# A change to a kernel

A Trainium2 kernel in Tile for eight cores. Each change is traced through the code before it is run; then its result is given, and at the end why.

## The inputs

From the reference program:

~~~python
kernel_name = 'mk_seq_preln_d1_jaxref_r8_76c04f'
_drawn_inputs = setup_float32
def setup_float32(seed: int=0):
    np.random.seed(seed)
    _w = jnp.asarray
    def _L0_attn_setup():
        import jax, jax.numpy as jnp
        import numpy as np
        D_MODEL = 128
        H = 16
        DH = D_MODEL // H
        WIN = 7
        PAD = WIN // 2
        B, L = (2, 512)
        key = jax.random.key(0)
        ks = jax.random.split(key, 12)
        s = lambda k, shape: jax.random.normal(k, shape, dtype=jnp.float32) * 0.02
        return {'x': jax.random.normal(ks[0], (B, L, D_MODEL), dtype=jnp.float32), 'wq': s(ks[1], (D_MODEL, D_MODEL)), 'wk': s(ks[2], (D_MODEL, D_MODEL)), 'wv': s(ks[3], (D_MODEL, D_MODEL)), 'wo': s(ks[4], (D_MODEL, D_MODEL)), 'bo': s(ks[5], (D_MODEL,)), 'cw1': s(ks[6], (H, 32, 1)), 'cb1': s(ks[7], (H, 32)), 'cw2': s(ks[8], (H, 32, 32)), 'cb2': s(ks[9], (H, 32)), 'cw3': s(ks[10], (H, 1, 32)), 'cb3': s(ks[11], (H, 1))}
    _L0_attn_in = _L0_attn_setup()
    def _L0_ffn_setup():
        import jax, jax.numpy as jnp
        import numpy as np
        HIDDEN = 128
        FFN = 512
        NUM_EXPERTS = 8
        TOP_K = 2
        BATCH, SEQ = (2, 256)
        key = jax.random.key(0)
        ks = jax.random.split(key, 6)
        s_h = 1.0 / np.sqrt(HIDDEN)
        s_f = 1.0 / np.sqrt(FFN)
        return {'hidden_states': jax.random.normal(ks[0], (BATCH, SEQ, HIDDEN), jnp.float32), 'gate_w': jax.random.uniform(ks[1], (HIDDEN, NUM_EXPERTS), jnp.float32, -s_h, s_h), 'gate_b': jax.random.uniform(ks[2], (NUM_EXPERTS,), jnp.float32, -s_h, s_h), 'w1': jax.random.uniform(ks[3], (NUM_EXPERTS, HIDDEN, FFN), jnp.float32, -s_h, s_h), 'w3': jax.random.uniform(ks[4], (NUM_EXPERTS, HIDDEN, FFN), jnp.float32, -s_h, s_h), 'w2': jax.random.uniform(ks[5], (NUM_EXPERTS, FFN, HIDDEN), jnp.float32, -s_f, s_f)}
    _L0_ffn_in = _L0_ffn_setup()
    _d = {'L0_attn_x': _L0_attn_in['x'], 'L0_attn_wq': _L0_attn_in['wq'], 'L0_attn_wk': _L0_attn_in['wk'], 'L0_attn_wv': _L0_attn_in['wv'], 'L0_attn_wo': _L0_attn_in['wo'], 'L0_attn_bo': _L0_attn_in['bo'], 'L0_attn_cw1': _L0_attn_in['cw1'], 'L0_attn_cb1': _L0_attn_in['cb1'], 'L0_attn_cw2': _L0_attn_in['cw2'], 'L0_attn_cb2': _L0_attn_in['cb2'], 'L0_attn_cw3': _L0_attn_in['cw3'], 'L0_attn_cb3': _L0_attn_in['cb3'], 'L0_ffn_gate_w': _L0_ffn_in['gate_w'], 'L0_ffn_gate_b': _L0_ffn_in['gate_b'], 'L0_ffn_w1': _L0_ffn_in['w1'], 'L0_ffn_w3': _L0_ffn_in['w3'], 'L0_ffn_w2': _L0_ffn_in['w2']}
    _x0 = _d['L0_attn_x']
    _d['L0_attn_x'] = jax.random.normal(jax.random.fold_in(jax.random.key(0), 1), (4, 1024, 128), dtype=_x0.dtype)
    del _x0
    return _d
def setup_float32(seed=0):
    import zlib
    import numpy as np
    out = dict(_drawn_inputs(seed))
    spreads = {}
    factors = {'L0_attn_wq': 8.0,
     'L0_attn_wk': 8.0,
     'L0_attn_wv': 2.694,
     'L0_attn_cw1': 64.0,
     'L0_attn_cb1': 64.0,
     'L0_attn_cw2': 64.0,
     'L0_attn_cb2': 64.0,
     'L0_attn_cw3': 64.0,
     'L0_ffn_gate_b': 3.245,
     'L0_attn_cb3': 8.0}
    for name, (base, spread) in spreads.items():
        noise = np.random.default_rng([zlib.crc32(name.encode()), seed]).standard_normal(out[name].shape)
        drawn = base * np.exp(spread * noise) if base else spread * noise
        out[name] = jnp.asarray(drawn.astype(out[name].dtype))
    for name, factor in factors.items():
        out[name] = (out[name] * factor).astype(out[name].dtype)
    return out
def setup_inputs():
    return {k: jnp.asarray(v).astype(jnp.bfloat16) for k, v in setup_float32(0).items()}
~~~

## The kernel

This version passes the check below.

~~~python
from concourse import mybir
import concourse.bass as bass
from concourse.ap import AP
from concourse.libnrt import CoreAddress, get_dma_mask_from_physical, logical_to_physical_core_id
F32 = mybir.dt.float32
BF = mybir.dt.bfloat16
U32 = mybir.dt.uint32
ALU = mybir.AluOpType
ACTF = mybir.ActivationFunctionType
AX = mybir.AxisListType
ET = mybir.EngineType
P = 128
D = 128
H = 16
W = 7
T = 512
NE = 8
FF = 512
EPS = 1e-5
def input_shard_spec():
    return {"L0_attn_x": (("core_a", "core_b"), None, None)}
def win(tile_ap, start, n):
    base = tile_ap[:, start:start + n]
    return AP(base.tensor, base.offset, [list(base.ap[0]), [1, W], [1, n]])
def bc(ap, axis, n):
    a = ap.unsqueeze(axis)
    s = list(a.shape)
    s[axis] = n
    return a.to_broadcast(s)
def kernel(tc, ins, outs):
    nc = tc.nc
    out = outs[0]
    I = {k.replace("L0_attn_", "").replace("L0_ffn_", "f_"): v[(slice(None),) * len(v.shape)] for k, v in ins.items()}
    x = I["x"]
    V, S, G, PE, SP = nc.vector, nc.scalar, nc.gpsimd, nc.tensor, nc.sync
    from contextlib import ExitStack
    with ExitStack() as es:
        cst = es.enter_context(tc.sbuf_pool(name="cst", bufs=1))
        wk = es.enter_context(tc.sbuf_pool(name="wk", bufs=2))
        hp = es.enter_context(tc.sbuf_pool(name="hp", bufs=4))
        ps = es.enter_context(tc.tile_pool(name="ps", bufs=1, space=bass.MemoryType.PSUM))
        def sb(shape, dt, name):
            return cst.tile(shape, dt, name=name)
        def bank(b, shape, dt=F32):
            return ps.tile(shape, dt, name="bank%d" % b, tag="bank%d" % b)
        xs = [sb([P, 2, 2, D], BF, "xs%d" % c) for c in range(2)]
        xr = x[0].rearrange("(h c p j) d -> c p h (j d)", h=2, p=P, c=2)
        xh = sb([6, D], BF, "xh")
        wn = sb([P, 4, D], BF, "wn")
        cw2s = sb([P, 4, 32], BF, "cw2s")
        cw1s = sb([P, 4], BF, "cw1s")
        cb1s = sb([P, 4], BF, "cb1s")
        cb2s = sb([P, 4], BF, "cb2s")
        cw3s = sb([P, 4], BF, "cw3s")
        cb3s = sb([1, H], BF, "cb3s")
        bob = sb([1, D], BF, "bob")
        gws = sb([P, NE], BF, "gws")
        gbs = sb([1, NE], BF, "gbs")
        w1s = sb([P, NE, FF], BF, "w1s")
        w3s = sb([P, NE, FF], BF, "w3s")
        w2s = sb([P, NE, 4, D], BF, "w2s")
        for c in range(2):
            SP.dma_start(out=xs[c][:].rearrange("p h j d -> p h (j d)"), in_=xr[c])
        for i, k in enumerate(("wq", "wk")):
            SP.dma_start(out=wn[:, i], in_=I[k][:, :])
        SP.dma_start(out=xh[:], in_=x[0, 509:515, :])
        with nc.allow_non_contiguous_dma(reason="tiny"):
            SP.dma_start(out=cw1s[:], in_=I["cw1"].rearrange("(t h) j o -> (h j) (t o)", h=4))
            SP.dma_start(out=cb1s[:], in_=I["cb1"].rearrange("(t h) j -> (h j) t", h=4))
            SP.dma_start(out=cw2s[:], in_=I["cw2"].rearrange("(t h) j i -> (h j) t i", h=4))
        SP.dma_start(out=wn[:, 2], in_=I["wv"][:, :])
        with nc.allow_non_contiguous_dma(reason="tiny"):
            SP.dma_start(out=cb2s[:], in_=I["cb2"].rearrange("(t h) j -> (h j) t", h=4))
            SP.dma_start(out=cw3s[:], in_=I["cw3"].rearrange("(t h) o i -> (h i) (t o)", h=4))
        SP.dma_start(out=cb3s[:], in_=I["cb3"].rearrange("h o -> o h"))
        SP.dma_start(out=wn[:, 3], in_=I["wo"][:, :])
        SP.dma_start(out=bob[:], in_=I["bo"].unsqueeze(0))
        SP.dma_start(out=gws[:], in_=I["f_gate_w"][:, :])
        SP.dma_start(out=gbs[:], in_=I["f_gate_b"].unsqueeze(0))
        for e0, e1 in ((0, 2), (2, 4), (4, 6), (6, 8)):
            SP.dma_start(out=w1s[:, e0:e1], in_=I["f_w1"][e0:e1].rearrange("e d f -> d e f"))
            SP.dma_start(out=w3s[:, e0:e1], in_=I["f_w3"][e0:e1].rearrange("e d f -> d e f"))
            SP.dma_start(out=w2s[:, e0:e1].rearrange("p e c d -> p e (c d)"),
                         in_=I["f_w2"][e0:e1].rearrange("e (p c) d -> p e (c d)", c=4))
        def stats(dst, src, rows=P):
            st = wk.tile([P, 6], F32, name="lnst", bufs=4)
            V.bn_stats(st[:rows], src)
            V.bn_aggr(dst, st[:rows])
        def rstd(mv, n):
            rs = wk.tile([P, n], F32, name="lnrs%d" % n)
            G.tensor_scalar(rs[:], mv[:, :, 1], EPS, 1.0, ALU.add, ALU.mult)
            G.tensor_tensor(rs[:], rs[:], mhalf[:, 0:n], ALU.pow)
            return rs
        B = {}
        def lnapply(dst, src, mv, rs):
            return V.tensor_scalar(dst, src, mv, rs, ALU.subtract, ALU.mult)
        g1 = sb([P, 4, W], F32, "g1")
        h1c = sb([P, 4, W], BF, "h1c")
        g2 = sb([P, 4, W], F32, "g2")
        h2c = sb([P, 4, W], F32, "h2c")
        warm = sb([P, 1], F32, "warm")
        cw3m = sb([P, 4, 4], BF, "cw3m")
        gm = sb([P, W, 4, 4], BF, "gm")
        cmx = sb([P, H], F32, "cmx")
        cz = sb([P, W, H], F32, "cz")
        csum = sb([P, H], F32, "csum")
        conn2 = sb([P, 2, W, H], BF, "conn2")
        wT = sb([P, 4, D], BF, "wT")
        xnT = sb([P, T + 6], BF, "xnT")
        qT = sb([P, T], BF, "qT")
        kT = sb([P, T + 6], BF, "kT")
        vT = sb([P, T + 6], BF, "vT")
        xnh = sb([6, D], BF, "xnh")
        xn1 = [sb([P, 2, D], BF, "xn1%d" % c) for c in range(2)]
        utri = sb([P, P], BF, "utri")
        io8 = sb([P, NE], F32, "io8")
        iop = sb([P, 1], F32, "iop")
        io1 = sb([P, P, 4], BF, "io1")
        every = sb([P, 8, 2, 2, D], BF, "every")
        cc = es.enter_context(tc.collective(replica_groups=[list(range(8))], shared_outs=[every[:]], sems=2))
        of = out.rearrange("b s d -> (b s) d").rearrange("(r c p j) d -> c p r (j d)", p=P, r=8, c=2)
        def p_xn1(c):
            for j in range(2):
                lnapply(xn1[c][:, j], xs[c][:, bass.ds(B["halfv"], 1), j], mv1[:, 2 * c + j, 0:1], B["rs1", c][:, j:j + 1])
        def p_pt(c, b):
            B["p", c] = bank(b, [P, 2, P], BF)
            for j in range(2):
                PE.transpose(B["p", c][:, j], xn1[c][:, j], idb[:])
        def p_xnT(c, eng):
            eng(xnT[:, 3 + c * 256:3 + (c + 1) * 256].rearrange("d (p j) -> d j p", j=2), B["p", c][:])
        def p_mm(i, c, b):
            o, n = (3 + c * 256, 256) if i == 0 else (c * 259, 259)
            B["m", i, c] = bank(b, [P, n])
            PE.matmul(B["m", i, c][:], lhsT=wT[:, i], rhs=xnT[:, o:o + n], start=True, stop=True)
        def p_ev(i, c, eng):
            o, n = (c * 256, 256) if i == 0 else (c * 259, 259)
            eng((qT, kT, vT)[i][:, o:o + n], B["m", i, c][:])
        def pair(shape, dt, name):
            return [sb(shape, dt, "%s%d" % (name, c)) for c in range(2)]
        prod, ee, u2, fw = pair([P, W, 256], BF, "prod"), pair([P, 2, W, H], BF, "ee"), pair([P, 2, 2, W * H], BF, "u2"), pair([P, 2, W, H], BF, "fw")
        mx, z, den = pair([P, 2, H], F32, "mx"), pair([P, 2, W, H], F32, "z"), pair([P, 2, H], F32, "den")
        fwT, prod2 = pair([W * H, 256], BF, "fwT"), pair([P, W, 256], BF, "prod2")
        x2, xn2, xn2T, mv2 = pair([P, 2, D], F32, "x2"), pair([P, 2, D], BF, "xn2"), pair([P, 256], BF, "xn2T"), pair([P, 2, 2], F32, "mv2")
        m8, i8, oh, sel = pair([P, 2, 8], F32, "m8"), pair([P, 2, 8], U32, "i8"), pair([P, 2, 2, NE], BF, "oh"), pair([P, 2, NE], BF, "sel")
        posm, Gt, wsl = pair([P, 2, NE], BF, "posm"), pair([P, 2, 2, P, 4], BF, "Gt"), pair([P, NE], F32, "wsl")
        dr = [es.enter_context(tc.tile_pool(name="dr%d" % c, bufs=1, space=bass.MemoryType.DRAM)).tile([P, 2 * NE], BF, name="dr%d" % c) for c in range(2)]
        owt = pair([P, 2, 2, NE], F32, "owt")
        dl, th, ww, cw = pair([P, 2], F32, "dl"), pair([P, 2], F32, "th"), pair([P, 2, 2], F32, "ww"), pair([P, 2, NE], BF, "cw")
        xg, ysb, CT, mines = pair([P, NE, P], BF, "xg"), pair([P, NE, P], BF, "ysb"), pair([P, P, 2, NE], BF, "CT"), pair([P, 2, D], BF, "mine")
        def warm_pe(n, b, N=4):
            w_ = bank(b, [P, 4, P])
            for _ in range(n):
                PE.matmul(w_[:, 0:N], lhsT=ones[:], rhs=bc(ones[:], 1, N), start=True, stop=True)
        def s_prod(c, h, eng=V):
            t = c * 256 + h[0]
            n = h[1] - h[0]
            eng.tensor_tensor(prod[c][:, :, h[0]:h[1]], bc(qT[:, t:t + n], 1, W), win(kT, t, n), ALU.mult)
        def s_sc(c, j, b):
            if j == 0:
                B["sc", c] = bank(b, [P, 2, W, H])
            for w in range(W):
                PE.matmul(B["sc", c][:, j, w], lhsT=prod[c][:, w, j * P:(j + 1) * P], rhs=hB[:], start=True, stop=True)
        def s_mx(c):
            V.tensor_reduce(mx[c][:], B["sc", c][:].rearrange("p j w h -> p j h w"), AX.X, ALU.max)
        def s_z(c):
            V.tensor_tensor(z[c][:], B["sc", c][:], bc(mx[c][:], 2, W), ALU.subtract)
        def s_ee(c):
            S.activation(ee[c][:], z[c][:], ACTF.Exp, scale=float(8.0 ** -0.5))
        def s_u2(c):
            V.tensor_tensor(u2[c][:], bc(ee[c][:].rearrange("p j w h -> p j (w h)"), 1, 2), bc(conn2[:].rearrange("p k w h -> p k (w h)"), 2, 2), ALU.mult)
        def s_den(c):
            V.tensor_reduce(den[c][:], u2[c][:, 1].rearrange("p j (w h) -> p j h w", w=W), AX.X, ALU.add)
        def s_rec(c):
            V.reciprocal(den[c][:], den[c][:])
        def s_fw(c):
            V.tensor_tensor(fw[c][:], u2[c][:, 0].rearrange("p j (w h) -> p j w h", w=W), bc(den[c][:], 2, W), ALU.mult)
        def s_pft(c, b):
            B["pft", c] = bank(b, [W * H, 2, P], BF)
            for j in range(2):
                PE.transpose(B["pft", c][:, j], fw[c][:, j].rearrange("p w h -> p (w h)"), idb[:])
        def s_fwT(c):
            S.copy(fwT[c][:], B["pft", c][:].rearrange("q j p -> q (j p)"))
        def s_pa(c, b):
            B["pa", c] = bank(b, [P, 2, D])
            for j in range(2):
                PE.matmul(B["pa", c][:, j], lhsT=idb[:], rhs=xs[c][:, bass.ds(B["halfp"], 1), j], start=(j == 0), stop=False, skip_group_check=True)
                PE.matmul(B["pa", c][:, j], lhsT=ones[0:1, :], rhs=bob[:], start=False, stop=False, skip_group_check=True)
        def s_pf(c, g, b):
            B["pf", c, g] = bank(b, [P, 2, 256])
            for w in range(2 * g, min(2 * g + 2, W)):
                PE.matmul(B["pf", c, g][:, w - 2 * g], lhsT=esel[:, w], rhs=fwT[c][:], start=True, stop=True)
        def s_fx(c, g):
            n = min(2, W - 2 * g)
            fx = hp.tile([P, 2, 256], BF, name="fx")
            S.copy(fx[:, 0:n], B["pf", c, g][:, 0:n])
            B["pf", c, g] = fx
        def s_p2(c, g, eng=V):
            n = min(2, W - 2 * g)
            eng.tensor_tensor(prod2[c][:, 2 * g:2 * g + n], B["pf", c, g][:, 0:n], win(vT, c * 256, 256)[:, 2 * g:2 * g + n], ALU.mult)
        def s_proj(c, g, last=False):
            ws = range(2 * g, min(2 * g + 2, W))
            for w in ws:
                for j in range(2):
                    PE.matmul(B["pa", c][:, j], lhsT=prod2[c][:, w].rearrange("d (p j) -> d j p", j=2)[:, j], rhs=wT[:, 3], start=False, stop=(last and w == ws[-1]), skip_group_check=True)
        def s_stats(c):
            sts = [wk.tile([P, 6], F32, name="lnst", bufs=4) for _ in range(2)]
            for j in range(2):
                V.bn_stats(sts[j][:], B["pa", c][:, j])
            for j in range(2):
                V.bn_aggr(mv2[c][:, j], sts[j][:])
        def s_rstd(c):
            B["rs", c] = rstd(mv2[c], 2)
        def s_apply(c):
            for j in range(2):
                lnapply(xn2[c][:, j], B["pa", c][:, j], mv2[c][:, j, 0:1], B["rs", c][:, j:j + 1])
        def s_x2(c):
            S.copy(x2[c][:], B["pa", c][:])
        def s_pt(c, b):
            B["pt", c] = bank(b, [P, 2, P], BF)
            for j in range(2):
                PE.transpose(B["pt", c][:, j], xn2[c][:, j], idb[:])
        def s_xn2T(c):
            S.copy(xn2T[c][:], B["pt", c][:].rearrange("d j p -> d (j p)"))
        def s_pgb(c, b):
            B["pg", c] = bank(b, [P, 2, NE])
            PE.matmul(B["pg", c][:], lhsT=ones[0:1, :], rhs=bc(gbs[:], 1, 2), start=True, stop=False, skip_group_check=True)
        def s_pg(c):
            for j in range(2):
                PE.matmul(B["pg", c][:, j], lhsT=xn2T[c][:, j * P:(j + 1) * P], rhs=gws[:], start=False, stop=True, skip_group_check=True)
        def s_top(c):
            for j in range(2):
                V.max(m8[c][:, j], B["pg", c][:, j])
            for j in range(2):
                V.max_index(i8[c][:, j], m8[c][:, j], B["pg", c][:, j])
        def s_oh(c):
            V.tensor_tensor(oh[c][:], bc(bc(io8[:], 1, 2), 1, 2), bc(i8[c][:, :, 0:2].rearrange("p j k -> p k j"), 3, NE), ALU.is_equal)
        def s_sel(c):
            V.tensor_tensor(sel[c][:], oh[c][:, 0], oh[c][:, 1], ALU.add)
        def s_pp(c, b):
            pp = B["pp", c] = bank(b, [P, 2, NE])
            for l, j, i in ((utri, 0, 0), (ones, 1, 0), (utri, 1, 1)):
                for k in range(2):
                    PE.matmul(pp[:, j], lhsT=l[:], rhs=oh[c][:, k, i], start=(i == 0 and k == 0), stop=(i == j and k == 1))
        def s_posm(c):
            V.tensor_tensor(posm[c][:], B["pp", c][:], sel[c][:], ALU.mult)
        def s_G(c, q):
            V.tensor_tensor(Gt[c][:, q], bc(io1[:], 1, 2), bc(posm[c][:, :, 4 * q:4 * q + 4], 2, P), ALU.is_equal)
        def s_dl(c):
            G.tensor_tensor(dl[c][:], m8[c][:, :, 0], m8[c][:, :, 1], ALU.subtract)
        def s_th(c):
            S.activation(th[c][:], dl[c][:], ACTF.Tanh, scale=0.5)
        def s_cw(c):
            G.tensor_scalar(ww[c][:, 0], th[c][:], 0.5, 0.5, ALU.mult, ALU.add)
            G.tensor_scalar(ww[c][:, 1], th[c][:], -0.5, 0.5, ALU.mult, ALU.add)
            G.tensor_tensor(owt[c][:], oh[c][:], bc(ww[c][:], 3, NE), ALU.mult)
            G.tensor_tensor(cw[c][:], owt[c][:, 0], owt[c][:, 1], ALU.add)
        def s_bc(c):
            SP.dma_start(out=dr[c][:], in_=posm[c][:].rearrange("p j e -> p (j e)"))
            SP.dma_start(out=CT[c][:].rearrange("s p j e -> s (p j e)"), in_=dr[c][:].rearrange("p x -> (p x)").unsqueeze(0).to_broadcast([P, P * 2 * NE]))
        def s_eq(c):
            V.tensor_scalar(CT[c][:], CT[c][:], iop[:, 0:1], None, ALU.is_equal)
        def s_wsl(c, b):
            B["wsl", c] = bank(b, [P, NE])
            for e in range(NE):
                for j in range(2):
                    PE.matmul(B["wsl", c][:, e:e + 1], lhsT=Gt[c][:, e // 4, j, :, e % 4], rhs=cw[c][:, j, e:e + 1], start=(j == 0), stop=(j == 1))
        def s_wcp(c):
            V.tensor_copy(wsl[c][:], B["wsl", c][:])
        def s_px(c, q, b):
            B["px", c, q] = bank(b, [P, P, 4])
            for j in range(2):
                PE.matmul(B["px", c, q][:], lhsT=xn2[c][:, j], rhs=Gt[c][:, q, j], start=(j == 0), stop=(j == 1))
        def s_G2(c, q, h):
            V.tensor_tensor(Gt[c][:, q, :, :, 2 * h:2 * h + 2], bc(io1[:, :, 0:2], 1, 2), bc(posm[c][:, :, 4 * q + 2 * h:4 * q + 2 * h + 2], 2, P), ALU.is_equal)
        def s_px2(c, q, h, b):
            B["px", c, q, h] = bank(b, [P, P, 2])
            for j in range(2):
                PE.matmul(B["px", c, q, h][:], lhsT=xn2[c][:, j], rhs=Gt[c][:, q, j, :, 2 * h:2 * h + 2], start=(j == 0), stop=(j == 1))
        def s_xg2(c, q, h):
            S.copy(xg[c][:, 4 * q + 2 * h:4 * q + 2 * h + 2], B["px", c, q, h][:].rearrange("d s e -> d e s"))
        def s_xg(c, q):
            S.copy(xg[c][:, 4 * q:4 * q + 4], B["px", c, q][:].rearrange("d s e -> d e s"))
        def m_p1(k):
            c, e = k // NE, k % NE
            p1 = B["p1", k] = bank(k % 2, [P, 4, P])
            for f in range(4):
                PE.matmul(p1[:, f], lhsT=w1s[:, e].rearrange("d (p c) -> d c p", c=4)[:, f], rhs=xg[c][:, e], start=True, stop=True)
        def m_p3(k):
            c, e = k // NE, k % NE
            p3 = B["p3", k] = bank(2 + k % 2, [P, 4, P])
            for f in range(4):
                PE.matmul(p3[:, f], lhsT=w3s[:, e].rearrange("d (p c) -> d c p", c=4)[:, f], rhs=xg[c][:, e], start=True, stop=True)
        def m_s1(k, parts=1):
            B["s1", k] = hp.tile([P, 4, P], BF, name="s1")
            n = 4 // parts
            for f in range(0, 4, n):
                S.activation(B["s1", k][:, f:f + n], B["p1", k][:, f:f + n], ACTF.Silu)
        def m_hh(k, parts=1):
            B["hh", k] = hp.tile([P, 4, P], BF, name="hh")
            n = 4 // parts
            for f in range(0, 4, n):
                V.tensor_tensor(B["hh", k][:, f:f + n], B["s1", k][:, f:f + n], B["p3", k][:, f:f + n], ALU.mult)
        def m_down(k, b):
            c, e = k // NE, k % NE
            if e % 4 == 0 or k >= 14:
                B["ys", k // 4] = bank(b, [P, 4, P])
            for f in range(4):
                PE.matmul(B["ys", k // 4][:, e % 4], lhsT=B["hh", k][:, f], rhs=w2s[:, e, f], start=(f == 0), stop=(f == 3))
        def s_ysb(c, e0, e1):
            for e in range(e0, e1):
                S.activation(ysb[c][:, e], B["ys", 2 * c + e0 // 4][:, e % 4], ACTF.Copy, scale=wsl[c][:, e:e + 1])
        def s_ysg(c, e0, e1):
            S.copy(ysb[c][:, e0:e1], B["ys", 2 * c + e0 // 4][:, e0 % 4:(e1 - 1) % 4 + 1])
            G.tensor_tensor(ysb[c][:, e0:e1], ysb[c][:, e0:e1], bc(wsl[c][:, e0:e1], 2, P), ALU.mult)
        def s_yp(c, b):
            B["yp", c] = bank(b, [P, 2, D])
        def s_scat(c, e0, e1):
            for e in range(e0, e1):
                for j in range(2):
                    PE.matmul(B["yp", c][:, j], lhsT=CT[c][:, :, j, e], rhs=ysb[c][:, e], start=(e == 0 and j == 0), stop=(e == NE - 1), skip_group_check=True)
        def s_mine(c):
            V.tensor_tensor(mines[c][:], B["yp", c][:], x2[c][:], ALU.add)
        ordered = dict(engines={ET.PE, ET.Activation, ET.DVE, ET.Pool})
        def send(c):
            mine = mines[c]
            for arm in tc.SwitchCoreId([ET.Pool, ET.SP], n=128):
                r = arm.logical % 8
                base = arm.logical - r
                dst = logical_to_physical_core_id(base, 0)
                if r == 0:
                    if c == 0:
                        cc.wait_entry_barrier(synchronizes=[every[:]])
                    G.tensor_copy(every[:, 0, c], mine[:])
                    tot = sum(bin(get_dma_mask_from_physical(logical_to_physical_core_id(base + q, 0), dst)).count("1") for q in range(1, 8))
                    cc.wait_inc(cc.sems[c], tot, acquire=[every[:, :, c]])
                    SP.dma_start(out=of[c], in_=every[:, :, c].rearrange("p r j d -> p r (j d)"))
                else:
                    me = logical_to_physical_core_id(arm.logical, 0)
                    pa_ = CoreAddress.from_physical(dst)
                    cc.remote_dma(every[:, r, c], mine[:], remote_sem=cc.sems[c], pid=pa_.pnc, routing_id=pa_.rid,
                                  dma_engine_mask=get_dma_mask_from_physical(me, dst))
        A_, V_ = S.copy, V.tensor_copy
        with tc.manual_schedule(**ordered):
            ones = sb([P, P], BF, "ones")
            V.memset(ones[:], 1.0)
            esel = sb([W * H, W, P], BF, "esel")
            V.memset(esel[:].rearrange("q w d -> q (w d)"), 1.0)
            halfv = B["halfv"] = V.partition_id() % 2
            hmask = sb([6, 2], F32, "hmask")
            V.memset(hmask[:], 1.0)
            G.affine_select(out=hmask[:, 0:1], in_=hmask[:, 0:1], pattern=[[0, 1]], compare_op=ALU.is_ge, fill=0.0, base=-3, channel_multiplier=1)
            G.affine_select(out=hmask[:, 1:2], in_=hmask[:, 1:2], pattern=[[0, 1]], compare_op=ALU.is_ge, fill=0.0, base=2, channel_multiplier=-1)
            idb = sb([P, P], BF, "idb")
            G.affine_select(out=idb[:], in_=ones[:], pattern=[[-1, P]], compare_op=ALU.is_equal, fill=0.0, base=0, channel_multiplier=1)
            posi = sb([P, P], mybir.dt.int32, "posi")
            G.iota(posi[:], pattern=[[1, P]], base=0, channel_multiplier=0)
            hB = sb([P, H], BF, "hB")
            m4 = sb([P, 4], BF, "m4")
            G.affine_select(out=hB[:], in_=ones[:, 0:H], pattern=[[-8, H]], compare_op=ALU.is_ge, fill=0.0, base=0, channel_multiplier=1)
            G.affine_select(out=hB[:], in_=hB[:], pattern=[[8, H]], compare_op=ALU.is_ge, fill=0.0, base=7, channel_multiplier=-1)
            G.affine_select(out=m4[:], in_=ones[:, 0:4], pattern=[[-32, 4]], compare_op=ALU.is_ge, fill=0.0, base=0, channel_multiplier=1)
            G.affine_select(out=m4[:], in_=m4[:], pattern=[[32, 4]], compare_op=ALU.is_ge, fill=0.0, base=31, channel_multiplier=-1)
            tl = sb([P, 1], F32, "tl")
            S.activation(tl[:], ones[:, 0:1], ACTF.Gelu)
            mhalf = sb([P, 5], F32, "mhalf")
            V.memset(mhalf[:], -0.5)
            pos = sb([P, W], F32, "pos")
            hI = sb([6, 6], BF, "hI")
            bd = sb([P, 4, P], BF, "bd")
            V.memset(bd[:].rearrange("p a b -> p (a b)"), 0.0)
            mv1 = sb([P, 5, 2], F32, "mv1")
            V.memset(mv1[:], 1.0)
            V.tensor_scalar(pos[:], posi[:, 0:W], 1.0 / 6.0, None, ALU.mult)
            V.tensor_scalar(hI[:], idb[0:6, 0:6], hmask[:, bass.ds(halfv, 1)], None, ALU.mult)
            warm_pe(9, 4)
            B["halfp"] = PE.partition_id() % 2
            st1 = [wk.tile([P, 6], F32, name="st1", bufs=5) for _ in range(5)]
            for j in range(2):
                V.bn_stats(st1[j][:], xs[0][:, bass.ds(halfv, 1), j])
            for j in range(2):
                V.bn_aggr(mv1[:, j], st1[j][:])
            B["rs1", 0] = rstd(mv1[:, 0:2], 2)
            for j in range(2):
                V.bn_stats(st1[2 + j][:], xs[1][:, bass.ds(halfv, 1), j])
            V.bn_stats(st1[4][0:6], xh[:])
            for j in range(2):
                V.bn_aggr(mv1[:, 2 + j], st1[2 + j][:])
            V.bn_aggr(mv1[0:6, 4], st1[4][0:6])
            B["rs1", 1] = rstd(mv1[:, 2:5], 3)
            G.tensor_tensor(cw3m[:], bc(cw3s[:], 2, 4), bc(m4[:], 1, 4), ALU.mult)
            G.affine_select(out=esel[:].rearrange("q w (h d) -> q w h d", d=8), in_=esel[:].rearrange("q w (h d) -> q w h d", d=8),
                            pattern=[[-16, W], [-1, H], [0, 8]], compare_op=ALU.is_equal, fill=0.0, base=0, channel_multiplier=1)
            pw = bank(5, [P, 3, D], BF)
            for i in range(2):
                PE.transpose(pw[:, i], wn[:, i], idb[:])
            p_xn1(0)
            V.tensor_tensor(g1[:], bc(cw1s[:], 2, W), bc(pos[:], 1, 4), ALU.mult)
            V.tensor_tensor(g1[:], g1[:], bc(cb1s[:], 2, W), ALU.add)
            A_(wT[:, 0:2], pw[:, 0:2])
            S.activation(h1c[:], g1[:], ACTF.Gelu)
            p_pt(0, 2)
            p_xnT(0, A_)
            for h in range(0, 1):
                r = slice(32 * h, 32 * h + 32)
                V.transpose(out=bd[r, :, r], in_=cw2s[r, :, :])
            lnapply(xnh[:], xh[:], mv1[0:6, 4, 0:1], B["rs1", 1][0:6, 2:3])
            pth = bank(0, [P, 6])
            PE.matmul(pth[:], lhsT=xnh[:], rhs=hI[:], start=True, stop=True)
            p_xn1(1)
            for h in range(1, 4):
                r = slice(32 * h, 32 * h + 32)
                V.transpose(out=bd[r, :, r], in_=cw2s[r, :, :])
            A_(xnT[:, 0:3], pth[:, 0:3])
            A_(xnT[:, T + 3:T + 6], pth[:, 3:6])
            p_mm(0, 0, 6)
            p_mm(1, 0, 7)
            p_pt(1, 3)
            warm_pe(1, 4, 2)
            p_ev(0, 0, A_)
            p_xnT(1, A_)
            p_ev(1, 0, V_)
            pc2 = bank(0, [P, 4, W])
            for t in range(4):
                PE.matmul(pc2[:, t], lhsT=bd[:, t], rhs=h1c[:, t], start=True, stop=True)
            V.tensor_tensor(g2[:], pc2[:], bc(cb2s[:], 2, W), ALU.add)
            S.activation(h2c[:], g2[:], ACTF.Gelu)
            p_mm(1, 1, 2)
            p_ev(1, 1, A_)
            p_mm(0, 1, 1)
            warm_pe(2, 4, 2)
            s_prod(0, (0, 128))
            p_ev(0, 1, A_)
            S.activation(warm[:], h2c[:, 0, 0:1], ACTF.Exp)
            pwo = bank(0, [P, 2, D], BF)
            for i in range(2):
                PE.transpose(pwo[:, i], wn[:, 2 + i], idb[:])
            warm_pe(2, 7, 2)
            V.tensor_tensor(gm[:], bc(h2c[:].rearrange("p t w -> p w t"), 3, 4), bc(cw3m[:], 1, W), ALU.mult)
            s_sc(0, 0, 4)
            pc3 = bank(5, [P, W, H])
            PE.matmul(pc3[:], lhsT=ones[:], rhs=gm[:].rearrange("p w t h -> p (w t h)"), start=True, stop=False)
            PE.matmul(pc3[:], lhsT=ones[0:1, :], rhs=bc(cb3s[:], 1, W), start=False, stop=True)
            s_prod(0, (128, 256))
            warm_pe(1, 3, 2)
            s_sc(0, 1, 4)
            warm_pe(4, 3)
            V.tensor_reduce(cmx[:], pc3[:].rearrange("p w h -> p h w"), AX.X, ALU.max)
            V.tensor_tensor(cz[:], pc3[:], bc(cmx[:], 1, W), ALU.subtract)
            s_mx(0)
            S.activation(conn2[:, 0], cz[:], ACTF.Exp)
            A_(wT[:, 2:4], pwo[:])
            s_prod(1, (0, 128), G)
            s_prod(1, (128, 256), G)
            p_mm(2, 0, 3)
            p_mm(2, 1, 6)
            s_pa(0, 7)
            warm_pe(4, 5)
            s_sc(1, 0, 6)
            s_sc(1, 1, 6)
            s_z(0)
            s_ee(0)
            p_ev(2, 0, A_)
            p_ev(2, 1, A_)
            V.tensor_reduce(csum[:], conn2[:, 0].rearrange("p w h -> p h w"), AX.X, ALU.add)
            V.scalar_tensor_tensor(conn2[:, 1], bc(csum[:], 1, W), 1e-9, conn2[:, 0], ALU.mult, ALU.add)
            G.affine_select(out=utri[:], in_=ones[:], pattern=[[1, P]], compare_op=ALU.is_ge, fill=0.0, base=0, channel_multiplier=-1)
            G.tensor_copy(io8[:], posi[:, 0:NE])
            G.iota(iop[:], pattern=[[0, 1]], base=1, channel_multiplier=1, allow_small_or_imprecise_dtypes=True)
            G.iota(io1[:], pattern=[[1, P], [0, 4]], base=1, channel_multiplier=0, allow_small_or_imprecise_dtypes=True)
            s_u2(0)
            s_den(0)
            s_rec(0)
            s_fw(0)
            s_pft(0, 5)
            warm_pe(2, 0, 2)
            s_fwT(0)
            s_mx(1)
            s_z(1)
            s_ee(1)
            for g, b in enumerate((0, 2, 1, 3)):
                s_pf(0, g, b)
            s_fx(0, 1)
            s_p2(0, 0)
            s_p2(0, 3)
            s_fx(0, 2)
            s_p2(0, 1)
            s_proj(0, 0)
            s_proj(0, 3, False)
            s_p2(0, 2)
            s_u2(1)
            s_proj(0, 1)
            s_proj(0, 2, True)
            S.activation(warm[:], ee[1][:, 0, 0, 0:1], ACTF.Silu)
            s_den(1)
            s_rec(1)
            s_pa(1, 6)
            warm_pe(5, 3, 2)
            s_stats(0)
            s_rstd(0)
            s_fw(1)
            s_pft(1, 4)
            s_fwT(1)
            s_pgb(0, 0)
            warm_pe(4, 3, 2)
            s_apply(0)
            s_pt(0, 5)
            s_xn2T(0)
            s_pf(1, 0, 2)
            s_fx(1, 0)
            s_pg(0)
            s_pf(1, 1, 3)
            s_p2(1, 0, G)
            s_fx(1, 1)
            s_p2(1, 1, G)
            s_top(0)
            s_oh(0)
            s_pf(1, 2, 2)
            warm_pe(2, 4, 2)
            s_pf(1, 3, 3)
            s_pp(0, 1)
            s_sel(0)
            s_fx(1, 2)
            s_fx(1, 3)
            s_x2(0)
            s_dl(0)
            warm_pe(3, 0, 2)
            s_posm(0)
            s_bc(0)
            s_G2(0, 0, 0)
            s_px2(0, 0, 0, 4)
            s_xg2(0, 0, 0)
            s_G2(0, 0, 1)
            s_px2(0, 0, 1, 5)
            s_xg2(0, 0, 1)
            s_G(0, 1)
            s_proj(1, 0)
            s_px(0, 1, 7)
            s_p2(1, 2)
            s_p2(1, 3)
            s_proj(1, 1)
            m_p1(0)
            s_proj(1, 2, False)
            s_proj(1, 3, True)
            m_p3(0)
            m_s1(0)
            s_stats(1)
            s_rstd(1)
            m_hh(0)
            for k in range(1, 14):
                m_p1(k)
                if k == 5:
                    s_wsl(0, 6)
                if k == 7:
                    s_px(1, 0, 7)
                if k == 8:
                    s_wsl(1, 7)
                if k == 9:
                    s_px(1, 1, 6)
                if k == 10:
                    s_yp(0, 7)
                    s_scat(0, 0, 4)
                if k == 12:
                    s_scat(0, 4, 8)
                m_p3(k)
                if k == 4:
                    s_xn2T(1)
                    s_pg(1)
                if k == 5:
                    s_pp(1, 7)
                if k >= 2:
                    m_down(k - 2, (4, 5, 4, 5)[(k - 2) // 4])
                if k == 2:
                    s_apply(1)
                if k == 3:
                    s_pgb(1, 5)
                    s_pt(1, 7)
                if k == 4:
                    s_top(1)
                    s_oh(1)
                    s_dl(1)
                if k == 5:
                    s_sel(1)
                    s_posm(1)
                    s_bc(1)
                    s_G(1, 0)
                if k == 6:
                    s_wcp(0)
                if k == 7:
                    s_xg(1, 0)
                    s_G(1, 1)
                if k == 8:
                    s_wcp(1)
                if k == 9:
                    s_eq(0)
                if k == 11:
                    s_xg(1, 1)
                    s_eq(1)
                if k == 13:
                    s_mine(0)
                m_s1(k)
                m_hh(k)
                if k == 1:
                    s_xg(0, 1)
                    s_x2(1)
                    s_th(0)
                    s_cw(0)
                if k == 5:
                    s_th(1)
                    s_cw(1)
                if k == 6:
                    s_ysg(0, 0, 4)
                if k == 10:
                    s_ysg(0, 4, 8)
        send(0)
        with tc.manual_schedule(**ordered):
            for k in range(14, 16):
                m_p1(k)
                m_p3(k)
                m_down(k - 2, 5)
                if k == 14:
                    s_ysg(1, 0, 4)
                m_s1(k, 1 if k < 15 else 2)
                m_hh(k, 1 if k < 15 else 2)
            s_yp(1, 6)
            s_scat(1, 0, 4)
            s_ysb(1, 4, 6)
            m_down(14, 4)
            s_ysb(1, 6, 7)
            m_down(15, 1)
            s_ysb(1, 7, 8)
            s_scat(1, 4, 7)
            s_scat(1, 7, 8)
            s_mine(1)
        send(1)
~~~

## The check

Each version is built for the chip and then run in the instruction-level simulator with its race detector on. The run must end, and the outputs must be finite and agree with the reference within bounds. A version can fail by a data race, a semaphore race, a deadlock, NaN or inf, wrong values, a read of memory that it has not written, or a refusal by the build. The simulator fills memory that was never written with NaN and refuses most reads of bytes that still belong to an earlier tile. Tile gives a tile its slot at its first write; tiles of one tag take their slots in the order in which the code first writes them, while other ready work may be reordered; a deadlock over slots is found when the kernel is built. The race detector takes semaphore waits and drains, with what follows from them, as order. Queue order serves between TensorE's matmuls and transposes, except in the row-tile case below; on another engine it does not order a compute instruction's write after an earlier compute instruction's read, whatever the distance. It also counts as data races, when nothing orders them, two engines on one PSUM bank and 32-partition quadrant, reads included; two matmuls from different row tiles of one tiling mode into one bank and quadrant; and two Pool instructions in which different Q7 cores both read or both write the same 16 partitions, the cores being counted from each operand's start partition. A wait on an engine's compute instruction covers its earlier compute instructions. Most reads of SBUF or PSUM bytes last written under another tensor's name are refused, padding included.

## Change 1, to the kernel above

~~~diff
--- before.py
+++ after.py
@@ -320,6 +320,51 @@
                     PE.matmul(B["yp", c][:, j], lhsT=CT[c][:, :, j, e], rhs=ysb[c][:, e], start=(e == 0 and j == 0), stop=(e == NE - 1), skip_group_check=True)
         def s_mine(c):
             V.tensor_tensor(mines[c][:], B["yp", c][:], x2[c][:], ALU.add)
+        most = sb([P, 2], F32, "most")
+        flag = sb([P, 1], mybir.dt.int32, "flag")
+        s1o, hho = sb([P, 4, P], BF, "s1o"), sb([P, 4, P], BF, "hho")
+        def s_most(c):
+            V.tensor_reduce(most[96:P, c:c + 1], B["pp", c][96:P, 1], AX.X, ALU.max)
+        def s_flag():
+            V.tensor_tensor(flag[96:P], most[96:P, 0:1], most[96:P, 1:2], ALU.max)
+        def overflow(c):
+            pos2, xg2, wsl2 = sb([P, 2, NE], BF, "pos2%d" % c), sb([P, NE, P], BF, "xg2%d" % c), sb([P, NE], F32, "wsl2%d" % c)
+            CT2, ysb2 = sb([P, 2, NE, P], BF, "CT2%d" % c), sb([P, NE, P], BF, "ysb2%d" % c)
+            V.tensor_scalar(pos2[:], posm[c][:], float(P), None, ALU.subtract)
+            for q in range(2):
+                V.tensor_tensor(Gt[c][:, q], bc(io1[:], 1, 2), bc(pos2[:, :, 4 * q:4 * q + 4], 2, P), ALU.is_equal)
+                px = bank(3, [P, P, 4])
+                for j in range(2):
+                    PE.matmul(px[:], lhsT=xn2[c][:, j], rhs=Gt[c][:, q, j], start=(j == 0), stop=(j == 1))
+                S.copy(xg2[:, 4 * q:4 * q + 4], px[:].rearrange("d s e -> d e s"))
+                pct = bank(6, [P, 2, 4, P], BF)
+                for e in range(4):
+                    for j in range(2):
+                        PE.transpose(pct[:, j, e], Gt[c][:, q, j, :, e], idb[:])
+                for j in range(2):
+                    S.copy(CT2[:, j, 4 * q:4 * q + 4], pct[:, j])
+            pw_ = bank(3, [P, NE])
+            for e in range(NE):
+                for j in range(2):
+                    PE.matmul(pw_[:, e:e + 1], lhsT=Gt[c][:, e // 4, j, :, e % 4], rhs=cw[c][:, j, e:e + 1], start=(j == 0), stop=(j == 1))
+            V.tensor_copy(wsl2[:], pw_[:])
+            for e in range(NE):
+                p1, p3 = bank(0, [P, 4, P]), bank(2, [P, 4, P])
+                for p, w in ((p1, w1s), (p3, w3s)):
+                    for f in range(4):
+                        PE.matmul(p[:, f], lhsT=w[:, e].rearrange("d (p c) -> d c p", c=4)[:, f], rhs=xg2[:, e], start=True, stop=True)
+                s1, hh = s1o, hho
+                S.activation(s1[:], p1[:], ACTF.Silu)
+                V.tensor_tensor(hh[:], s1[:], p3[:], ALU.mult)
+                py = bank(1, [P, P])
+                for f in range(4):
+                    PE.matmul(py[:], lhsT=hh[:, f], rhs=w2s[:, e, f], start=(f == 0), stop=(f == 3))
+                S.activation(ysb2[:, e], py[:], ACTF.Copy, scale=wsl2[:, e:e + 1])
+            yo = bank(6, [P, 2, D])
+            for e in range(NE):
+                for j in range(2):
+                    PE.matmul(yo[:, j], lhsT=CT2[:, j, e], rhs=ysb2[:, e], start=(e == 0 and j == 0), stop=(e == NE - 1), skip_group_check=True)
+            V.tensor_tensor(x2[c][:], x2[c][:], yo[:], ALU.add)
         ordered = dict(engines={ET.PE, ET.Activation, ET.DVE, ET.Pool})
         def send(c):
             mine = mines[c]
@@ -533,6 +578,7 @@
             s_px2(0, 0, 1, 5)
             s_xg2(0, 0, 1)
             s_G(0, 1)
+            s_most(0)
             s_proj(1, 0)
             s_px(0, 1, 7)
             s_p2(1, 2)
@@ -546,7 +592,7 @@
             s_stats(1)
             s_rstd(1)
             m_hh(0)
-            for k in range(1, 14):
+            for k in range(1, 16):
                 m_p1(k)
                 if k == 5:
                     s_wsl(0, 6)
@@ -584,6 +630,8 @@
                     s_bc(1)
                     s_G(1, 0)
                 if k == 6:
+                    s_most(1)
+                    s_flag()
                     s_wcp(0)
                 if k == 7:
                     s_xg(1, 0)
@@ -597,8 +645,10 @@
                     s_eq(1)
                 if k == 13:
                     s_mine(0)
-                m_s1(k)
-                m_hh(k)
+                if k == 14:
+                    s_ysg(1, 0, 4)
+                m_s1(k, 1 if k < 15 else 2)
+                m_hh(k, 1 if k < 15 else 2)
                 if k == 1:
                     s_xg(0, 1)
                     s_x2(1)
@@ -611,16 +661,13 @@
                     s_ysg(0, 0, 4)
                 if k == 10:
                     s_ysg(0, 4, 8)
+            count = nc.values_load(flag[P - 1:P, 0:1], min_val=0, max_val=2 * P, skip_runtime_bounds_check_because="a count of the 256 tokens of a chunk")
+        with tc.If(count > 128):
+            for c in range(2):
+                overflow(c)
+            s_mine(0)
         send(0)
         with tc.manual_schedule(**ordered):
-            for k in range(14, 16):
-                m_p1(k)
-                m_p3(k)
-                m_down(k - 2, 5)
-                if k == 14:
-                    s_ysg(1, 0, 4)
-                m_s1(k, 1 if k < 15 else 2)
-                m_hh(k, 1 if k < 15 else 2)
             s_yp(1, 6)
             s_scat(1, 0, 4)
             s_ysb(1, 4, 6)
~~~

### Trace

1. The hunks, in order.
 - Hunk 1 adds `most` [P,2] F32, `flag` [P,1] int32, `s1o` and `hho`, the helpers `s_most` and `s_flag`, and `overflow(c)`. The last has five new SBUF tiles per chunk and uses banks 3, 6, 0, 2, 1.
 - Hunk 2 calls `s_most(0)` after `s_G(0, 1)`, reading `B["pp",0]` in bank 1.
 - Hunk 3 extends the loop to `range(1, 16)`.
 - Hunk 4 calls `s_most(1)` and `s_flag()` at k=6, reading `B["pp",1]` in bank 7.
 - Hunk 5 moves `s_ysg(1, 0, 4)` and the two-part `m_s1`/`m_hh` into the loop.
 - Hunk 6 adds `values_load`, a `tc.If` with two overflows and a second `s_mine(0)`, and removes the k=14..15 loop after `send(0)`.

2. Does `s_most(0)` still find `pp` in bank 1? `s_pp(0, 1)` writes it. From there to `s_most(0)` the banks first written are 4 and 5 (`s_px2`), and bank 0 by `warm_pe(3, 0, 2)`. The next bank 1 tile is `m_p1(1)` with `k % 2` = 1, later in code. The read therefore precedes the handover, and Tile makes `m_p1(1)` wait for the release.

3. The same question for chunk 1. `s_pp(1, 7)` runs at k=5 and `s_most(1)` at k=6. The next bank 7 tile is `s_px(1, 0, 7)` at k=7. Before it, bank 7 held `s_pt(1, 7)` from k=3, read by `s_xn2T(1)` at k=4. The read falls inside the life of the tile.

4. Operands of the flag. `B["pp", c][96:P, 1]` is [32, 8] in PSUM, reduced along X into `most[96:P, c:c+1]`, [32, 1] F32 in SBUF. `s_flag` takes two SBUF inputs, both starting at partition 96, so the different-quadrant hazard the Trainium skill states for VectorE does not arise. It writes all 32 rows of `flag[96:P]`, and the load reads only row 127. `utri` keeps ones where f − p ≥ 0, so row 127 of j=1 is the sum of all `oh` over both j and both k: the count per expert. The largest count is 256, within `max_val=2 * P`. It is a whole number, so the int32 conversion is exact.

5. Loop trips. k=1: `m_p1` bank 1, `m_p3` bank 3, no `m_down`. k=8: `m_down(6, 5)`, index (8−2)//4 = 1. k=14: index 12//4 = 3 gives bank 5, and k−2 = 12 has e=4, so a new `ys` 3 is taken in bank 5. k=15: `m_down(13, 5)` continues it, since 13 < 14. These match the removed `m_down(k - 2, 5)`. Bank 5's previous tile is `ys` 1, copied by `s_ysg(0, 4, 8)` at k=10.

6. Does the moved `s_ysg(1, 0, 4)` have its inputs? `ys` 2 is written by `m_down(8..11)`, the last at k=13. `wsl[1]` is written at k=8 by `s_wcp(1)`. The call is at k=14, so both exist.

7. Waits that leave with the removed block: none are written by hand; Tile creates them. The order against `send(0)` changes. Pool now performs `s_ysg(1, 0, 4)` before the send; that needs only local data, so no core waits on another in a circle. The entry barrier and `wait_inc` lines are unchanged.

8. Slots across the `If`. Live when it is reached: `hh` 14 and 15 (tag `hh`, 4 slots), `ys` 3 in bank 5, `yp` 0 in bank 7. Could the overflow's tiles block on one of these? It takes banks 3, 6, 0, 2, 1, whose last tiles are p3 15, px(1,1), p1 14, p3 14 and p1 15. All have been read: `m_hh(15)`, `s_xg(1, 1)` at k=11, `m_s1(14)`, `m_hh(14)`, `m_s1(15)`. The activations go to `s1o` and `hho` in `cst`, so no `hp` slot is asked for while 14 and 15 are held. After the `If`, `s_yp(1, 6)`, `m_down(14, 4)` and `m_down(15, 1)` reuse banks 6, 4, 1. Bank 4's `ys` 2 was copied at k=14; in banks 6 and 1 the last tiles, `yo` and `py`, have all their readers inside the branch. No cycle.

9. Shapes in the branch. `px` [P,128,4] F32 is 2048 bytes; `pct` [P,2,4,128] BF is 2048; `p1` and `p3` are 2048; `yo` is 1024. Each fits one bank. The transposes are BF to BF, into contiguous runs of 128. `yo` starts only at e=0, j=0; the j=1 columns then find clear bits and overwrite, the idiom the Trainium skill gives for groups with disjoint columns in a bank. `pw_` starts once per column, and each pair of matmuls finishes before the next start.

10. Values in the branch. `pos2` is `posm` − 128, integers from −128 to 128, exact in bf16. `Gt` then matches slots 129..256 against 1..128. Unselected tokens give −128 and match nothing. `CT2` is [slot, j, e, token], a legal stationary operand for tokens j. The old `Gt` is overwritten after its last readers: `s_wsl(1, 7)` at k=8 and `s_px(1, 1, 6)` at k=9.

11. Does the correction reach the output? `x2[c]` gains `yo`. Chunk 0 repeats `s_mine(0)`, which reads `yp` 0; bank 7 receives no later tile, so its data remain. It rewrites `mines[0]` before `send(0)`. Chunk 1's `s_mine(1)` comes afterwards. If the branch is skipped, `mines[0]` holds the k=13 result, as before.

12. New SBUF. Per chunk: 32 + 2048 + 32 + 4096 + 2048 bytes; twice that is about 16.5 KB, plus 2 KB for `s1o` and `hho`. The big tiles (weights 24 KB, `every` 8 KB, `Gt`, `CT`, `xg`, `ysb`, `prod`) leave the sum well short of 208 KiB.

13. Could the register load race? `flag` is written once at k=6 and never again; the loads stand at the block's end, and Tile owes them a wait on the VectorE write. The comparison has the form `tc.If(rv < n)`. How `values_load` interacts with a manual schedule is not visible in the printed lines; nothing there contradicts it.

14. Weighing. No printed line yields a certain fault. The riskiest new access is the second read of `yp` 0 inside the `If`, closed by `s_yp(1, 6)` taking bank 6 and not 7; next is `s_most(0)` in bank 1, closed by `m_p1(1)` coming later. The remaining doubt is the control flow around the register load. The forecast is a pass.

Verdict before the run: it passes the check (chance of passing: 75 in 100).

### Result

The version passed the check.

## Why change 1 passed

A near version deadlocked:

~~~text
concourse.bass_interp.DeadlockException: Deadlock detected!
Tile hh_1097 (needed by I-1029, BassTileConditionalBlock from kernel.py::664) is waiting for a slot of tag 'hh' (without tag= or offset=, a tile's tag is its name) of pool 'hp' (bufs=4); only 2 of that tag's slots are held (by hh_1018, hh_999), but this control-flow block can't start until as many are free as its body uses.
If the tiles on a line above must be live at the same time, raise bufs= for their tag or give some of them another tag.
Core 0, ins I-1499, BassTileSwitchBlock from kernel.py::370 deadlocked waiting for instruction I-1498, InstTensorTensor from kernel.py::322 to complete in instruction I-1499
[cut]
~~~

From that version to this one:

~~~diff
--- before.py
+++ after.py
@@ -323,4 +323,5 @@
         most = sb([P, 2], F32, "most")
         flag = sb([P, 1], mybir.dt.int32, "flag")
+        s1o, hho = sb([P, 4, P], BF, "s1o"), sb([P, 4, P], BF, "hho")
         def s_most(c):
             V.tensor_reduce(most[96:P, c:c + 1], B["pp", c][96:P, 1], AX.X, ALU.max)
@@ -333,5 +334,5 @@
             for q in range(2):
                 V.tensor_tensor(Gt[c][:, q], bc(io1[:], 1, 2), bc(pos2[:, :, 4 * q:4 * q + 4], 2, P), ALU.is_equal)
-                px = bank(5, [P, P, 4])
+                px = bank(3, [P, P, 4])
                 for j in range(2):
                     PE.matmul(px[:], lhsT=xn2[c][:, j], rhs=Gt[c][:, q, j], start=(j == 0), stop=(j == 1))
@@ -343,5 +344,5 @@
                 for j in range(2):
                     S.copy(CT2[:, j, 4 * q:4 * q + 4], pct[:, j])
-            pw_ = bank(5, [P, NE])
+            pw_ = bank(3, [P, NE])
             for e in range(NE):
                 for j in range(2):
@@ -353,5 +354,5 @@
                     for f in range(4):
                         PE.matmul(p[:, f], lhsT=w[:, e].rearrange("d (p c) -> d c p", c=4)[:, f], rhs=xg2[:, e], start=True, stop=True)
-                s1, hh = hp.tile([P, 4, P], BF, name="s1"), hp.tile([P, 4, P], BF, name="hh")
+                s1, hh = s1o, hho
                 S.activation(s1[:], p1[:], ACTF.Silu)
                 V.tensor_tensor(hh[:], s1[:], p3[:], ALU.mult)
~~~

The place most likely to break is slots across `tc.If`. When the block is reached, `hh` 14 and 15 are unread: `m_down(14, 4)` and `m_down(15, 1)` stand after the block. `ys` 3 holds bank 5 until `s_ysb(1, 4, 6)`, also after it. The rule comes from the message: a control-flow block "can't start until as many are free as its body uses".

`s1, hh = s1o, hho` keeps the passing version right. Those tiles belong to `cst`, so the body asks for no `hp` slot.

The near version took `hp.tile([P, 4, P], BF, name="hh")` for eight experts in each of two chunks. Tag `hh` has `bufs=4`, and `hh_1018` and `hh_999` (likely 14 and 15) held two. The body evidently needed more than the two left, and the holders' readers came only after the block: a cycle found while building.

It also took `px` and `pw_` from bank 5, whose one slot `ys` 3 held. By the same rule that would likely block too; the shown message does not name it (not run alone). With `bank(3, ...)`, the body uses banks 3, 6, 0, 2 and 1, whose readers all precede the `If`. Banks 5 and 7 take no new tile in the body; its `s_mine(0)` only reads `yp` 0 in bank 7.

On a chip. No chip run of this version is shown, and a pass in the simulator leaves that open.

The trace in hindsight. The forecast was right. Step 8 decided it: it lists `hh` 14, 15, `ys` 3 and `yp` 0 as live, and finds every bank of the body already read and no `hp` slot asked for. It did not state that the block can't start until as many slots are free as its body uses, a rule that the message supplies. Step 14 ranked the second read of `yp` 0 first, while the near run broke on tag `hh`.

Step 13 is false in "The comparison has the form `tc.If(rv < n)`": the code has `tc.If(count > 128)`. The other counts hold, among them 8256 bytes per chunk, so 16512 for both.

Step 13 left `values_load` under the manual schedule open; the pass settles that it builds and runs. Whether the branch body ran is not shown.

To carry over. When a conditional block is put between the writers and the readers of pooled tiles, list the slots and PSUM banks still held at its entry and check that each tag its body uses has enough free slots without any release that comes after the block.
